# Chunked delta-rule attention followed by a routed mixture of experts

A Trainium2 kernel in raw Bass, and a series of changes to it. Each change is traced through the code, then its result is given.

The kernel takes 2048 tokens in 16 tiles of 128 and works in raw engine programs, one per engine, ordered by counting semaphores. For each tile it normalises, projects, convolves and activates the inputs, turns queries and keys to channel layout, and inverts a triangular matrix per head in doubling levels, with four heads in each of two halves. Matmul results of the inversion go to the PSUM banks `pY` and `pZT`; the scalar engine copies `pY` into `Yst`, `Y5` or `Y6`, and the vector engine merges `pZT` into `Tst`, `T64` and `TiT`. The state `S` is carried from tile to tile, after which come the output projection, a second norm, gate logits and a shared expert. Routing then sorts rows by expert, and the last part runs the routed experts on the sorted rows.

## The inputs

The reference program's inputs, by name, type and shape:

~~~text
L0_attn_hidden_states: float32 [1, 2048, 512]
L0_attn_Wq: float32 [512, 512]
L0_attn_Wk: float32 [512, 512]
L0_attn_Wv: float32 [512, 512]
L0_attn_Wb: float32 [512, 8]
L0_attn_conv_q: float32 [512, 4]
L0_attn_conv_k: float32 [512, 4]
L0_attn_conv_v: float32 [512, 4]
L0_attn_norm_w: float32 [64]
L0_attn_Wo: float32 [512, 512]
L0_ffn_gate_w: float32 [16, 512]
L0_ffn_expert_up_w: float32 [16, 704, 512]
L0_ffn_expert_down_w: float32 [16, 512, 352]
L0_ffn_shared_up_w: float32 [1408, 512]
L0_ffn_shared_down_w: float32 [512, 704]
~~~

## The kernel

This version passes the check below. Parts that the changes do not touch are left out, as marked.

~~~python
from contextlib import ExitStack
import concourse.bass as bass
from concourse import mybir
F32 = mybir.dt.float32
I32 = mybir.dt.int32
ALU = mybir.AluOpType
ACT = mybir.ActivationFunctionType
AX = mybir.AxisListType
P = 128
T, D = 2048, 512
H, DH = 8, 64
NT = T // P
DC = D // P
HH = H // 2
TAPS = 4
HALO = TAPS - 1
LEVELS = 6
E = 16
LN_EPS, L2_EPS, RMS_EPS = 1e-5, 1e-6, 1e-5
I = 352
IC = [P, P, I - 2 * P]
UPW = DC * 2 * I
DNW = len(IC) * D
B = 32
BLOCKS = P // B
T_STARTS = 4
T_SIGNALS = {1: 2, 2: 2, 3: 2, 4: 2, 5: 3, 6: 1}
T_UPDATES = 2 * sum(T_SIGNALS.values())
Y_SIGNALS = {1: 1, 2: 1, 3: 1, 4: 1, 5: 2, 6: 1}
Y_COPIES = 2 * sum(Y_SIGNALS.values())
def through(signals, k, hf, n=None):
    n = signals[k] if n is None else n
    return 2 * sum(signals[i] for i in range(1, k)) + signals[k] * hf + n
class Tile:
    def __init__(self, v, par):
        self.v, self.par = v, par
def wait_tile(eng, sem, tile, per_tile=1, k=None):
    k = per_tile if k is None else k
    eng.wait_ge(sem, tile.v * per_tile + k)
def wait_before(eng, sem, tile, per_tile=1, back=1):
    if isinstance(tile.v, int) and tile.v < back:
        return
    eng.wait_ge(sem, (tile.v - (back - 1)) * per_tile)
class Chain:
    def __init__(self, eng, sem, per_tile):
        self.eng, self.sem, self.n, self.k = eng, sem, per_tile, 0
    def begin(self, tile):
        assert self.k in (0, self.n), (self.k, self.n)
        self.tile, self.k = tile, 0
        self.started = not (isinstance(tile.v, int) and tile.v == 0)
    def done(self, ins):
        ins.then_inc(self.sem, 1)
        self.k += 1
        return self.k
    def wait(self, k=None):
        k = self.k if k is None else k
        if k or self.started:
            self.eng.wait_ge(self.sem, self.tile.v * self.n + k)
# ... lines 59 to 72 left out
def attention(nc, es, x_d, wq_d, wk_d, wv_d, wb_d, cq_d, ck_d, cv_d, nw_d, wo_d, gw_d, wup_d, wdn_d, xall, lg, acc_d, xs_d):
    def sb(name, shape, dt=F32):
        return es.enter_context(nc.sbuf_tensor(name, shape, dt))
    def sem(name):
        return es.enter_context(nc.semaphore(name))
# ... lines 78 to 109 left out
    QT, KT, KBT = ([sb(f"{n}{i}", [P, DC, P]) for i in range(2)] for n in ("QT", "KT", "KBT"))
# ... lines 111 to 117 left out
    S = sb("S", [P, HH * DH])
    R, U = sb("R", [P, 2, HH, DH]), sb("U", [P, 2, HH, DH])
# ... lines 120 to 128 left out
    def bank(name):
        return es.enter_context(nc.psum_tensor(name, [P, D], F32))
# ... lines 131 to 137 left out
    (s_xload, s_wload, s_wo, s_iota, s_const, s_masks, s_wos, s_S0,
     s_stats, s_r1, s_xn, s_xTp, s_xnT, s_proj, s_raw, s_conv, s_sil, s_bp, s_th, s_beta, s_nbeta,
     s_tokp, s_tok, s_sq, s_vb, s_ss, s_rqk, s_knorm, s_back, s_qkT,
     s_D1, s_AT, s_T0, s_PT, s_Y, s_Ys, s_Z, s_T, s_Rp, s_R, s_Up, s_U, s_Op, s_O, s_Sp, s_S,
     s_so, s_ro, s_on, s_oTp, s_oT, s_yp, s_x2, s_r2, s_x2n, s_x2Tp, s_x2nT, s_lgp, s_lg,
     c_dF, c_dD, c_dB, c_aF, c_init) = (sem(n) for n in (
        "x_loaded", "w_loaded", "wo_loaded", "iota_done", "const_done", "masks_done", "wo_scaled", "S_zeroed",
        "ln1_stats", "ln1_rstd", "xn_ready", "xnT_psum", "xnT_ready", "proj_psum", "raw_ready", "conv_done",
        "silu_done", "beta_psum", "tanh_done", "beta_ready", "nbeta_ready",
        "tok_psum", "tok_ready", "tok_squared", "vb_ready", "qk_sums", "qk_rnorm", "qk_normed", "back_psum", "qkT_ready",
        "gram_psum", "AT_ready", "T_started", "PT_ready", "Y_psum", "Y_ready", "Z_psum", "T_updated",
        "R_psum", "R_ready", "U_psum", "U_ready", "O_psum", "O_ready", "S_psum", "S_ready",
        "o_sums", "o_rnorm", "on_ready", "oT_psum", "oT_ready", "y_psum", "x2_ready", "ln2_rstd", "x2n_ready",
        "x2nT_psum", "x2nT_ready", "logit_psum", "logits_ready",
        "dve_front", "dve_delta", "dve_back", "act_front", "init_chain"))
    def heads(ap):
        return ap.rearrange("p (h d) -> p h d", d=DH)
    def mats(ap):
        return ap.rearrange("p (h n) -> p h n", n=P)
    def stack(ap):
        return ap[:, 0:HH * B].rearrange("p (h n) -> p h n", n=B)
    def over_blocks(ap):
        return ap.unsqueeze(2).to_broadcast([P, HH, BLOCKS, B])
    def blocks(ap):
        return ap.rearrange("p h (b n) -> p h b n", n=B)
    def over_heads(ap):
        return ap.unsqueeze(2).to_broadcast([P, H, DH])
    def by_half(buf, hf):
        return buf[:, :].rearrange("p (n f d) -> p f n d", f=2, d=DH)[:, hf]
    def settle(eng):
        eng.nop(nofuse=True)
        eng.wait_ge(s_const, 5)
    def over_mats(ap):
        return ap.unsqueeze(1).to_broadcast([P, HH, P])
    def over_stack(ap):
        return ap.unsqueeze(1).to_broadcast([P, HH, B])
    with nc.Block() as block:
        @block.sync
        def _(sp):
            xv = x_d.rearrange("b (t p) d -> p (b t) d", p=P)
            for g in range(4):
                sp.dma_start(xall[:, 4 * g:4 * g + 4, :], xv[:, 4 * g:4 * g + 4, :]).then_inc(s_xload, 16)
                if g == 0:
                    for i, w in enumerate((wq_d, wk_d, wv_d)):
                        sp.dma_start(w3[:, i], w.rearrange("(c p) n -> p c n", p=P)).then_inc(s_wload, 16)
                    sp.dma_start(wb[:, :, :], wb_d.rearrange("(c p) n -> p c n", p=P)).then_inc(s_wload, 16)
                    for i, w in enumerate((cq_d, ck_d, cv_d)):
                        sp.dma_start(cw[:, DC * i:DC * i + DC, :], w.rearrange("(c p) n -> p c n", p=P))\
# ... lines 186 to 188 left out
            sp.dma_start(wo[:, :, :], wo_d.rearrange("(c p) n -> p c n", p=P)).then_inc(s_wo, 16)
            sp.dma_start(gw[:, :, :], gw_d.rearrange("(c p) n -> p c n", p=P)).then_inc(s_wo, 16)
            sp.dma_start(wsh[:, 0:UPW].rearrange("p (c n) -> p c n", c=DC),
                         wup_d[E].rearrange("(c p) n -> p c n", p=P)).then_inc(s_wsh, 16)
# ... lines 193 to 203 left out
            def step(t, nxt, prev, old):
                if old:
                    wait_tile(sp, s_hacc, old)
                    sp.dma_start(av[old.v], x2r[old.par][:, :]).then_inc(s_st2[old.par], 16)
# ... lines 208 to 211 left out
        def _(pool):
# ... lines 213 to 227 left out
            def rstd1(t):
                wait_tile(pool, s_stats, t)
                wait_before(pool, s_xn, t)
                pool.tensor_tensor(r1[:, :], ve1[:, :], nhalf[:, 0:1], ALU.pow).then_inc(s_r1, 1)
# ... lines 232 to 246 left out
            def o_rnorm(t):
                wait_tile(pool, s_so, t)
                wait_before(pool, s_on, t)
                pool.tensor_tensor(ro[:, :], so[:, :], nhalf[:, 0:H], ALU.pow).then_inc(s_ro, 1)
            def rstd2(t):
                wait_tile(pool, s_x2, t, 2)
                wait_before(pool, s_x2n, t)
                pool.tensor_tensor(r2[:, :], ve2[:, :], nhalf[:, 0:1], ALU.pow).then_inc(s_r2, 1)
            def t64_blocks(t, hf):
                wait_tile(pool, s_T, t, T_UPDATES, through(T_SIGNALS, 4, hf))
                wait_before(pool, s_Z, t, 2 * LEVELS)
                settle(pool)
                for b in range(2):
                    rows = slice(B * b, B * b + B)
                    pool.tensor_copy(T64[hf][rows, :, B * b:B * b + B], Tst[hf][rows, :, :]).then_inc(s_T64, 1)
            pool.wait_ge(s_clear, 2 * 4)
            def step(t, nxt, prev, old):
# ... lines 264 to 277 left out
        def _(act):
            cf = Chain(act, c_aF, 3)
            def xT_copy(t):
                wait_tile(act, s_xTp, t)
                wait_before(act, s_bp, t)
                act.activation(xnT[:, :, :], mats(pF[0][:, :]), ACT.Copy).then_inc(s_xnT, 1)
            def raw_copy(t, i):
                if i == 0:
# ... lines 286 to 294 left out
                wait_tile(act, s_proj, t, 3, i + 1)
                act.activation(raw[:, sec, HALO:], mats(pF[(i + 1) % 2][:, :]), ACT.Copy).then_inc(s_raw, 1)
            def silu(t, i):
                sec = slice(DC * i, DC * i + DC)
                wait_tile(act, s_conv, t, 3 * 4, 4 * i + 4)
                act.activation(sil[:, sec, :], acc[:, sec, :], ACT.Silu).then_inc(s_sil, 1)
            def tanh(t):
                wait_tile(act, s_bp, t)
                wait_before(act, s_beta, t)
                act.activation(th[:, :], pF[0][:, 0:H], ACT.Tanh, scale=0.5).then_inc(s_th, 1)
            def tok_copy(t, i):
                wait_tile(act, s_tokp, t, 3, i + 1)
                wait_before(act, s_knorm, t, 3)
                act.activation(tok[:, i, :], pF[(1, 0)[i]][:, :], ACT.Copy).then_inc(s_tok, 1)
                wait_before(act, s_ss, t, 2)
                act.activation(sq[:, i, :], pF[(1, 0)[i]][:, :], ACT.Square).then_inc(s_sq, 1)
            def back_copy(t, i):
                dst = (QT, KT, KBT)[i][t.par]
                wait_tile(act, s_back, t, 3, i + 1)
                wait_before(act, s_Op, t, back=2)
                act.activation(dst[:, :, :], mats(pF[i % 2][:, :]), ACT.Copy,
                               scale=DH ** -0.5 if i == 0 else 1.0).then_inc(s_qkT, 1)
            def ab_copy(t, hf):
                wait_tile(act, s_D1, t, 2, hf + 1)
                wait_before(act, s_Z, t, 2 * LEVELS)
                wait_before(act, s_T0, t, T_STARTS)
                for b in range(BLOCKS):
                    rows = slice(B * b, B * b + B)
                    act.activation(AB[hf][rows, :, rows], mats(pZ[hf][rows, :])[:, :, rows], ACT.Copy).then_inc(s_AB, 1)
            def a56_copy(t, hf):
                wait_before(act, s_Z, t, 2 * LEVELS)
                for b in (0, 2):
                    rows, cols = slice(B * b, B * b + B), slice(B * b + B, B * b + 2 * B)
                    act.activation(A5[hf][rows, :, cols], mats(pZ[hf][rows, :])[:, :, cols], ACT.Copy).then_inc(s_AT, 1)
                act.activation(A6[hf][:, :, :], mats(pZ[hf][0:DH, :])[:, :, DH:P], ACT.Copy).then_inc(s_AT, 1)
            def y_copy(t, k, hf):
                wait_tile(act, s_Y, t, 2 * LEVELS, 2 * k - 1 + hf)
# ... lines 332 to 335 left out
                if k < 5:
                    act.activation(Yst[hf][:, :, :], stack(pY[hf][:, :]), ACT.Copy).then_inc(s_Ys, 1)
                elif k == 5:
                    for b in (1, 3):
                        rows, cols = slice(B * b, B * b + B), slice(B * (b - 1), B * b)
                        act.activation(Y5[hf][rows, :, cols], stack(pY[hf][rows, :]), ACT.Copy).then_inc(s_Ys, 1)
                else:
                    act.activation(Y6[hf][DH:P, :, :], mats(pY[hf][DH:P, :])[:, :, 0:DH], ACT.Copy)\
                       .then_inc(s_Ys, 1)
            def u_copy(t):
                wait_tile(act, s_Up, t)
                wait_before(act, s_Sp, t)
                act.activation(U[:, :, :, :], pZT[0][:, :].rearrange("p (f n d) -> p f n d", f=2, d=DH), ACT.Copy)\
                   .then_inc(s_U, 1)
            def o_copy(t):
                wait_tile(act, s_Op, t)
                wait_before(act, s_on, t)
                for hf in range(2):
                    o = heads(pZ[hf][:, 0:HH * DH])
                    act.activation(by_half(osb, hf), o, ACT.Copy).then_inc(s_O, 1)
                    act.activation(by_half(osq, hf), o, ACT.Square).then_inc(s_O, 1)
            def oT_copy(t):
                wait_tile(act, s_oTp, t)
                wait_before(act, s_yp, t)
                act.activation(oT[:, :, :], mats(pF[1][:, :]), ACT.Copy).then_inc(s_oT, 1)
            def x2T_copy(t):
                wait_tile(act, s_x2Tp, t)
                wait_before(act, s_lgp, t)
                wait_before(act, s_hu, t)
                act.activation(x2g[:, :, :], mats(pF[0][:, :]), ACT.Copy).then_inc(s_x2nT, 1)
            def keep_x2n(t):
                wait_tile(act, s_x2n, t)
                act.activation(xall[:, t.v, :], x2n[:, :], ACT.Copy).then_inc(s_xkeep, 1)
            def shared_silu(t):
                wait_tile(act, s_hg, t)
                wait_before(act, s_ha, t)
                act.activation(ssg[:, :, :], mats(pZ[0][:, 0:len(IC) * P]), ACT.Silu).then_inc(s_hs, 1)
            def step(t, nxt, prev, old):
                if t:
# ... lines 375 to 416 left out
        def _(pe):
            def xT(t):
                wait_tile(pe, s_xn, t)
                wait_before(pe, s_qkT, t, 3)
                for c in range(DC):
                    mm = pe.transpose(pF[0][:, c * P:(c + 1) * P], xn[:, c * P:(c + 1) * P], ident[:, :])
                mm.then_inc(s_xTp, 1)
            def project(t, i):
                if i == 0:
                    wait_tile(pe, s_xnT, t)
                if i == 2:
                    wait_tile(pe, s_raw, t, 3, 1)
                if i == 1:
                    wait_tile(pe, s_xnT, t)
                for c in range(DC):
                    for k in range(DC):
                        mm = pe.matmul(pF[(i + 1) % 2][:, c * P:(c + 1) * P], w3[:, i, k, c * P:(c + 1) * P],
                                       xnT[:, k, :], start=(k == 0), stop=(k == DC - 1))
                mm.then_inc(s_proj, 1)
            def betas(t):
                wait_tile(pe, s_raw, t, 3, 2)
                for k in range(DC):
                    mm = pe.matmul(pF[0][:, 0:H], xnT[:, k, :], wb[:, k, :], start=(k == 0), stop=(k == DC - 1))
                mm.then_inc(s_bp, 1)
            def to_tokens(t, i):
                wait_tile(pe, s_sil, t, 3, i + 1)
                if i == 0:
                    wait_tile(pe, s_raw, t, 3, 3)
                elif i == 1:
                    wait_tile(pe, s_th, t)
                else:
                    wait_tile(pe, s_sq, t, 2, 1)
                for c in range(DC):
                    mm = pe.transpose(pF[(1, 0, 1)[i]][:, c * P:(c + 1) * P], sil[:, DC * i + c, :], ident[:, :])
                mm.then_inc(s_tokp, 1)
            def to_channels(t, i):
                src = (qn, kn[t.par], nkb)[i]
                wait_tile(pe, s_knorm, t, 3, i + 1)
                if i == 0:
                    wait_tile(pe, s_sq, t, 2, 2)
                elif i == 1:
                    wait_tile(pe, s_vb, t)
                else:
                    wait_tile(pe, s_qkT, t, 3, 1)
                for c in range(DC):
                    mm = pe.transpose(pF[i % 2][:, c * P:(c + 1) * P], src[:, c * P:(c + 1) * P], ident[:, :])
                mm.then_inc(s_back, 1)
            def gram(t, hf):
                if hf == 0:
                    wait_tile(pe, s_qkT, t, 3)
                    wait_before(pe, s_O, t, 4)
                    wait_before(pe, s_S, t)
                q, k, kb = QT[t.par], KT[t.par], KBT[t.par]
                for n in range(HH):
                    rows, cols = slice(DH * hf, DH * hf + DH), slice(n * P, (n + 1) * P)
                    pe.matmul(pZ[hf][:, cols], k[rows, n, :], kb[rows, n, :], start=True, stop=True)
                    mm = pe.matmul(pZT[hf][:, cols], k[rows, n, :], q[rows, n, :], start=True, stop=True)
                mm.then_inc(s_D1, 1)
            def stack_a(t, hf):
                wait_tile(pe, s_AB, t, 2 * BLOCKS, BLOCKS * (hf + 1))
                for n in range(HH):
                    mm = pe.matmul(pY[hf][:, n * B:(n + 1) * B], AB[hf][:, n, :], ident_st[:, :], start=True, stop=True)
                mm.then_inc(s_st, 1)
            def level_y(t, k, hf):
                if k == 1:
                    wait_tile(pe, s_T0, t, T_STARTS, 2 * hf + 2)
                else:
                    wait_tile(pe, s_Ys, t, Y_COPIES, through(Y_SIGNALS, k - 1, hf))
                    wait_tile(pe, s_T, t, T_UPDATES, through(T_SIGNALS, k - 1, hf, 1))
                if k == 5:
                    wait_tile(pe, s_AT, t, 2 * 3, 3 * (hf + 1))
                if k == LEVELS:
                    wait_tile(pe, s_T64, t, 2 * 2, 2 * (hf + 1))
                    settle(pe)
                for n in range(HH):
                    if k < LEVELS:
                        mm = pe.matmul(pY[hf][:, n * B:(n + 1) * B], (AB if k < 5 else A5)[hf][:, n, :],
                                       Tst[hf][:, n, :], start=True, stop=True)
                    else:
                        mm = pe.matmul(pY[hf][DH:P, n * P:n * P + DH], A6[hf][:, n, :], T64[hf][:, n, :],
                                       start=True, stop=True)
                mm.then_inc(s_Y, 1)
            def level_z(t, k, hf):
                wait_tile(pe, s_Ys, t, Y_COPIES, through(Y_SIGNALS, k, hf))
                if k == 1:
                    wait_tile(pe, s_PT, t, 2, hf + 1)
                else:
                    wait_tile(pe, s_T, t, T_UPDATES, through(T_SIGNALS, k - 1, hf))
                if k == LEVELS:
                    settle(pe)
                for n in range(HH):
                    if k < 5:
                        mm = pe.matmul(pZT[hf][:, n * B:(n + 1) * B], TiT[hf][:, n, :], Yst[hf][:, n, :],
                                       start=True, stop=True)
                    elif k == 5:
                        lo = HH * 2 * B + n * B
                        pe.matmul(pZT[hf][:, lo:lo + B], TiT[hf][:, n, :], Y5[hf][:, n, 0:B], start=True, stop=True)
                        mm = pe.matmul(pZT[hf][:, n * 2 * B:(n + 1) * 2 * B].rearrange("p (g m) -> p g m", g=2),
                                       Y5[hf][:, n, :],
                                       TiT[hf][:, n, :].rearrange("p (g o m) -> p g o m", g=2, o=2)[:, :, 1],
                                       start=True, stop=True)
                    else:
                        mm = pe.matmul(pZT[hf][0:DH, n * P + DH:(n + 1) * P], Y6[hf][DH:P, n, :],
                                       TiT[hf][DH:P, n, DH:P], start=True, stop=True)
                mm.then_inc(s_Z, 1)
            def state_out(t):
                wait_tile(pe, s_Ys, t, Y_COPIES)
                if isinstance(t.v, int) and t.v == 0:
                    pe.wait_ge(s_S0, 1)
                else:
                    wait_before(pe, s_S, t)
                for hf in range(2):
                    rows = slice(DH * hf, DH * hf + DH)
                    for n in range(HH):
                        mm = pe.matmul(pY[hf][:, n * DH:(n + 1) * DH], KBT[t.par][rows, n, :],
                                       S[rows, n * DH:(n + 1) * DH], start=True, stop=True)
                    mm.then_inc(s_Rp, 1)
            def solve(t):
                wait_tile(pe, s_T, t, T_UPDATES)
                for hf in range(2):
                    wait_tile(pe, s_R, t, 2, hf + 1)
                    for n in range(HH):
                        mm = pe.matmul(pZT[0][:, (HH * hf + n) * DH:(HH * hf + n + 1) * DH], TiT[hf][:, n, :],
                                       R[:, hf, n, :], start=True, stop=True)
                mm.then_inc(s_Up, 1)
            def outputs(t, old):
                wait_tile(pe, s_U, t)
                if old:
                    wait_tile(pe, s_ha, old)
                for hf in range(2):
                    rows = slice(DH * hf, DH * hf + DH)
                    for n in range(HH):
                        o = pZ[hf][:, n * DH:(n + 1) * DH]
# ... lines 550 to 559 left out
            def oT_turn(t, nxt):
                wait_tile(pe, s_on, t)
                wait_before(pe, s_lg, t)
                if nxt:
                    wait_tile(pe, s_raw, nxt, 3, 3)
                for c in range(DC):
                    mm = pe.transpose(pF[1][:, c * P:(c + 1) * P], on[:, c * P:(c + 1) * P], ident[:, :])
                mm.then_inc(s_oTp, 1)
            def out_proj(t, nxt):
# ... lines 569 to 575 left out
                for k in range(DC):
                    mm = pe.matmul(pF[0][:, :], oT[:, k, :], wo[:, k, :], start=(k == 0), stop=(k == DC - 1))
                mm.then_inc(s_yp, 1)
            def x2T(t, nxt):
                wait_tile(pe, s_x2n, t)
                if nxt:
                    wait_tile(pe, s_sq, nxt, 2, 2)
                for c in range(DC):
                    mm = pe.transpose(pF[0][:, c * P:(c + 1) * P], x2n[:, c * P:(c + 1) * P], ident[:, :])
                mm.then_inc(s_x2Tp, 1)
            def gate(t, nxt):
                wait_tile(pe, s_x2nT, t)
                if nxt:
                    wait_tile(pe, s_vb, nxt)
                for k in range(DC):
                    mm = pe.matmul(pF[1][:, 0:E], x2g[:, k, :], gw[:, k, :], start=(k == 0), stop=(k == DC - 1))
                mm.then_inc(s_lgp, 1)
            def shared_up(t, part):
                if isinstance(t.v, int) and t.v == 0:
                    pe.wait_ge(s_wsh, 3 * 16)
                for c in range(len(IC)):
                    for k in range(DC):
                        lo = 2 * I * k + I * part + P * c
                        mm = pe.matmul(pZ[part][:, c * P:(c + 1) * P], wsh[:, lo:lo + P], x2g[:, k, :],
                                       start=(k == 0), stop=(k == DC - 1))
                mm.then_inc((s_hg, s_hu)[part], 1)
            def shared_gate(t, cur, prev):
                wait_tile(pe, s_x2nT, t)
                if cur:
                    wait_tile(pe, s_AT, cur, 2 * 3, 3)
                elif prev:
                    wait_tile(pe, s_O, prev, 4)
                shared_up(t, 0)
            def shared_ups(t, cur):
                if cur:
                    wait_tile(pe, s_AT, cur, 2 * 3)
                wait_before(pe, s_ha, t)
                shared_up(t, 1)
            def shared_down(t, newer):
                wait_tile(pe, s_ha, t)
                if newer:
                    wait_tile(pe, s_x2nT, newer)
                for c in range(len(IC)):
                    mm = pe.matmul(pF[0][:, :], sa[0:IC[c], c, :], wsh[0:IC[c], UPW + D * c:UPW + D * (c + 1)],
                                   start=(c == 0), stop=(c == len(IC) - 1))
                mm.then_inc(s_hd, 1)
# ... lines 622 to 682 left out
            def to_tokens_q(nxt, prev):
                if prev:
                    wait_tile(pe, s_oT, prev)
                to_tokens(nxt, 0)
            def to_tokens_k(nxt, prev):
                if prev:
                    wait_tile(pe, s_x2, prev, 2, 1)
                to_tokens(nxt, 1)
            run_tiles(pe, step)
        @block.vector
        def _(dve):
# ... lines 694 to 702 left out
            for b in range(BLOCKS):
                rows = slice(B * b, B * b + B)
                dve.tensor_copy(dist_st[rows, :], dist_lo[rows, rows]).then_inc(c_init, 1)
                dve.tensor_copy(ident_st[rows, :], ident[rows, rows]).then_inc(c_init, 1)
                n += 2
            for src, dst, width in ((dist_st, m_lo, B), (dist_up, m_up, P)):
# ... lines 709 to 727 left out
            def ln1_stats(t):
                fr.begin(t)
                if isinstance(t.v, int) and t.v < 2:
                    dve.wait_ge(s_xload, 16 if t.v == 0 else 4 * 16)
                fr.wait(0)
                wait_before(dve, s_xn, t)
# ... lines 734 to 739 left out
                wait_before(dve, s_r1, t)
                dve.tensor_scalar(ve1[:, :], mv1[:, 1:2], LN_EPS, None, ALU.add).then_inc(s_stats, 1)
            def make_xn(t):
                wait_tile(dve, s_r1, t)
                wait_before(dve, s_xTp, t)
                dve.tensor_scalar(xn[:, :], xall[:, t.v, :], mv1[:, 0:1], r1[:, 0:1], ALU.subtract, ALU.mult)\
                   .then_inc(s_xn, 1)
# ... lines 747 to 765 left out
            def betas(t):
                wait_tile(dve, s_th, t)
                wait_before(dve, s_knorm, t, 3)
                wait_before(dve, s_vb, t)
                dve.tensor_scalar(nbeta[:, :], th[:, :], -0.5, -0.5, ALU.mult, ALU.add)\
                   .then_inc(s_nbeta, 1)
                dve.tensor_scalar(beta[:, :], th[:, :], 0.5, 0.5, ALU.mult, ALU.add).then_inc(s_beta, 1)
            def sums(t, i):
                wait_tile(dve, s_sq, t, 2, i + 1)
                wait_before(dve, s_rqk, t)
                a = fr.done(dve.tensor_reduce(ss[:, H * i:H * i + H], heads(sq[:, i, :]), AX.X, ALU.add))
                fr.wait(a)
                dve.tensor_scalar(ss[:, H * i:H * i + H], ss[:, H * i:H * i + H], L2_EPS, None, ALU.add)\
                   .then_inc(s_ss, 1)
            def make_vb(t):
                wait_tile(dve, s_tokp, t, 3, 3)
                wait_tile(dve, s_beta, t)
                wait_before(dve, s_R, t, 2, back=2)
                dve.tensor_tensor(heads(vb[t.par][:, :]), heads(pF[1][:, :]), over_heads(beta[:, :]), ALU.mult)\
                   .then_inc(s_vb, 1)
            def start_t(t, hf):
# ... lines 787 to 791 left out
                if hf == 0:
                    wait_before(dve, s_T, t, T_UPDATES)
                a = de.done(dve.tensor_copy(TiT[hf][:, :, :], over_mats(ident[:, :])))
                b = de.done(dve.tensor_copy(Tst[hf][:, :, :], ident_st[:, :].unsqueeze(1).to_broadcast([P, HH, B])))
                wait_tile(dve, s_D1, t, 2, hf + 1)
                dve.tensor_tensor(PT[hf][:, :, :], mats(pZT[hf][:, :]), over_mats(causal[:, :]), ALU.mult)\
                   .then_inc(s_PT, 1)
                de.wait(b)
                wait_tile(dve, s_AB, t, 2 * BLOCKS, BLOCKS * (hf + 1))
                settle(dve)
                dve.copy_predicated(TiT[hf][:, :, :], over_mats(m_up[:, 0, :]), AB[hf][:, :, :]).then_inc(s_T0, 1)
                wait_tile(dve, s_st, t, 2, hf + 1)
                settle(dve)
                dve.copy_predicated(Tst[hf][:, :, :], over_stack(m_lo[:, 0, :]), stack(pY[hf][:, :])).then_inc(s_T0, 1)
            def update_t(t, k, hf):
                wait_tile(dve, s_Z, t, 2 * LEVELS, 2 * k - 1 + hf)
                if k == 1:
                    wait_tile(dve, s_T0, t, T_STARTS, 2 * hf + 2)
                else:
                    wait_tile(dve, s_T, t, T_UPDATES, through(T_SIGNALS, k - 1, hf))
                if k < 5:
                    settle(dve)
                    dve.copy_predicated(Tst[hf][:, :, :], over_stack(m_lo[:, k, :]), stack(pZT[hf][:, :]))\
                       .then_inc(s_T, 1)
                    a = de.done(dve.transpose(ZTs[hf][:, :, :].rearrange("p h n -> p (h n)"), pZT[hf][:, 0:HH * B]))
                    de.wait(a)
                    settle(dve)
                    dve.copy_predicated(blocks(TiT[hf][:, :, :]),
                                        blocks(m_up[:, k:k + 1, :]).to_broadcast([P, HH, BLOCKS, B]),
                                        over_blocks(ZTs[hf][:, :, :])).then_inc(s_T, 1)
                elif k == 5:
                    wait_tile(dve, s_T64, t, 2 * 2, 2 * (hf + 1))
                    dve.tensor_copy(T64[hf][B:2 * B, :, 0:B], stack(pZT[hf][B:2 * B, HH * 2 * B:])).then_inc(s_T, 1)
                    for g in range(2):
                        rows = slice(DH * g, DH * g + B)
                        dve.tensor_copy(TiT[hf][rows, :, DH * g + B:DH * g + 2 * B],
                                        pZT[hf][rows, 0:HH * 2 * B].rearrange("p (h g m) -> p h g m", g=2, m=B)[:, :, g])\
                           .then_inc(s_T, 1)
                else:
                    dve.tensor_copy(TiT[hf][0:DH, :, DH:P], mats(pZT[hf][0:DH, :])[:, :, DH:P]).then_inc(s_T, 1)
            def make_r(t):
                wait_tile(dve, s_vb, t)
                wait_before(dve, s_Up, t)
                for hf in range(2):
                    wait_tile(dve, s_Rp, t, 2, hf + 1)
                    dve.tensor_tensor(R[:, hf], heads(pY[hf][:, 0:HH * DH]), by_half(vb[t.par], hf), ALU.add)\
                       .then_inc(s_R, 1)
            def update_s(t):
                wait_tile(dve, s_Sp, t)
                wait_before(dve, s_S, t)
                if isinstance(t.v, int) and t.v == 0:
                    dve.wait_ge(s_S0, 1)
                dve.tensor_tensor(S[:, :], S[:, :], pZT[1][:, 0:HH * DH], ALU.add).then_inc(s_S, 1)
            def o_sums(t):
                wait_tile(dve, s_O, t, 4)
                wait_before(dve, s_ro, t)
                ba.begin(t)
                a = ba.done(dve.tensor_reduce(so[:, :], heads(osq[:, :]), AX.X, ALU.add))
                ba.wait(a)
                dve.tensor_scalar(so[:, :], so[:, :], 1.0 / DH, RMS_EPS, ALU.mult, ALU.add).then_inc(s_so, 1)
            def make_on(t):
                wait_tile(dve, s_ro, t)
                wait_before(dve, s_oTp, t)
                dve.tensor_tensor(heads(on[:, :]), heads(osb[:, :]), over_heads(ro[:, :]), ALU.mult).then_inc(s_on, 1)
            def make_x2(t):
                wait_tile(dve, s_yp, t)
                if not (isinstance(t.v, int) and t.v < 2):
                    dve.wait_ge(s_st2[t.par], (t.v - t.par) * 8)
                dve.tensor_tensor(x2r[t.par][:, :], xall[:, t.v, :], pF[0][:, :], ALU.add).then_inc(s_x2, 1)
                wait_tile(dve, s_x2, t, 2, 1)
                settle(dve)
# ... lines 863 to 868 left out
                wait_before(dve, s_r2, t)
                dve.tensor_scalar(ve2[:, :], mv2[:, 1:2], LN_EPS, None, ALU.add).then_inc(s_x2, 1)
            def make_x2n(t):
                wait_tile(dve, s_r2, t)
                wait_before(dve, s_x2Tp, t)
                wait_before(dve, s_xkeep, t)
                dve.tensor_scalar(x2n[:, :], x2r[t.par][:, :], mv2[:, 0:1], r2[:, 0:1], ALU.subtract, ALU.mult)\
                   .then_inc(s_x2n, 1)
            def shared_gated(t):
                wait_tile(dve, s_hs, t)
                wait_tile(dve, s_hu, t)
                wait_before(dve, s_hd, t)
                dve.tensor_tensor(sa[:, :, :], ssg[:, :, :], mats(pZ[1][:, 0:len(IC) * P]), ALU.mult).then_inc(s_ha, 1)
            def shared_add(t):
                wait_tile(dve, s_hd, t)
                dve.tensor_tensor(x2r[t.par][:, :], x2r[t.par][:, :], pF[0][:, :], ALU.add).then_inc(s_hacc, 1)
            def logits(t):
                wait_tile(dve, s_lgp, t)
                dve.tensor_copy(lg[:, t.v, :], pF[1][:, 0:E]).then_inc(s_lg, 1)
            def step(t, nxt, prev, old):
                if nxt:
# ... lines 890 to 929 left out
G, TOPG, K = 4, 2, 4
NE = E + 2
NQ = 80
assert NQ == K * T // P + E
NS = 3
def routing(nc, es, lg, wsel, pos, qslot, qexp, tiles_to):
    def sb(name, shape, dt=F32):
        return es.enter_context(nc.sbuf_tensor(name, shape, dt))
# ... lines 938 to 948 left out
    pre = es.enter_context(nc.psum_tensor("pre", [P, NT * E], F32))
    tot = es.enter_context(nc.psum_tensor("tot", [P, NT * E], F32))
    s_z, s_e, s_d, s_k, s_sel, s_cnt = (es.enter_context(nc.semaphore(n)) for n in (
        "z_ready", "exp_done", "route_chain", "route_consts", "sel_ready", "counts_psum"))
    def over(ap, n):
        return ap.unsqueeze(2).to_broadcast([P, NT, n])
    with nc.Block() as block:
        @block.scalar
        def _(act):
            act.wait_ge(s_z, 1)
            act.activation(z[:, :, :], z[:, :, :], ACT.Exp).then_inc(s_e, 1)
        @block.gpsimd
        def _(pool):
            pool.memset(before[:, :], 1.0).then_inc(s_k, 1)
            pool.memset(ones[:, :], 1.0).then_inc(s_k, 1)
            pool.iota(qi[:, :], pattern=[[1, NQ]], base=0, channel_multiplier=0,
                      allow_small_or_imprecise_dtypes=True).then_inc(s_k, 1)
            pool.wait_ge(s_k, 3)
            pool.affine_select(out=before[:, :], in_=before[:, :], compare_op=ALU.is_gt, fill=0.0,
                               base=0, pattern=[[1, P]], channel_multiplier=-1).then_inc(s_k, 1)
        @block.tensor
        def _(pe):
            pe.wait_ge(s_k, 4)
            pe.wait_ge(s_sel, 1)
            flat = sel[:, :, :].rearrange("p t e -> p (t e)")
            pe.matmul(pre[:, :], before[:, :], flat, start=True, stop=True).then_inc(s_cnt, 1)
            pe.matmul(tot[:, :], ones[:, :], flat, start=True, stop=True).then_inc(s_cnt, 1)
        @block.vector
        def _(dve):
            n = [0]
            def link(ins):
                ins.then_inc(s_d, 1)
                n[0] += 1
                dve.wait_ge(s_d, n[0])
# ... lines 983 to 1054 left out
def experts(nc, es, wup_d, wdn_d, xs_d, ys_d, acc_d, xall, wsel, pos, qslot, qexp, tiles_to, out):
    N = 512
    NG = T // N
    TPG = N // P
    def sb(name, shape, dt=F32):
        return es.enter_context(nc.sbuf_tensor(name, shape, dt))
    def sem(name):
        return es.enter_context(nc.semaphore(name))
# ... lines 1063 to 1074 left out
    def bank(n):
        return es.enter_context(nc.psum_tensor(n, [P, N], F32))
# ... lines 1077 to 1091 left out
    DNF = TPG * NG // 2
    def wup(slot, k):
        return w[:, slot, 2 * I * k:2 * I * (k + 1)]
    def wdn(slot, c):
        return w[:, slot, UPW + D * c:UPW + D * (c + 1)]
# ... lines 1097 to 1105 left out
    def first(q):
        return isinstance(q, int) and q == 0
    def last(q):
        return isinstance(q, int) and q >= NQ - 1
    def end(q):
        return isinstance(q, int) and q == NQ
    def wait_pos(eng, s, value):
        if not (isinstance(value, int) and value <= 0):
            eng.wait_ge(s, value)
    with nc.Block() as block:
# ... lines 1116 to 1126 left out
            def body(q, par):
                if not (isinstance(q, int) and q >= NQ - 2):
                    sp.wait_ge(s_xTp, q + 1)
                    sp.dma_start(xs[par][:, :], xv[q + 2]).then_inc(s_xl[par], 16)
                if not first(q):
                    sp.wait_ge(s_y, q)
                    sp.dma_start(yv[q - 1], y[1 - par][:, :]).then_inc(s_ys[1 - par], 16)
# ... lines 1134 to 1140 left out
        def _(pool):
            def load(s, expert):
                b = s % NS
                pool.dma_start(w[:, b, 0:UPW].rearrange("p (c n) -> p c n", c=DC),
                               wup_d[expert].rearrange("(c p) n -> p c n", p=P)).then_inc(s_w, 16)
                pool.dma_start(w[:, b, UPW:UPW + 2 * D].rearrange("p (c n) -> p c n", c=2),
                               wdn_d[expert, 0:2 * P, :].rearrange("(c p) n -> p c n", p=P)).then_inc(s_w, 16)
                pool.dma_start(w[0:IC[2], b, UPW + 2 * D:UPW + DNW], wdn_d[expert, 2 * P:I, :]).then_inc(s_w, 16)
# ... lines 1149 to 1153 left out
            for i in range(NT):
                for j in range(K):
                    pool.indirect_dma_start(out=xs_d[:, :], out_offset=bass.IndirectOffsetOnAxis(
                        ap=pos[:, i, j:j + 1], axis=0), in_=xall[:, i, :], in_offset=None).then_inc(s_scat, 16)
                if i in (1, 3):
                    s = (i + 1) // 2
                    pool.wait_ge(s_w, 48 * s)
                    load(s, s - 1)
            for s in range(NS, NE):
# ... lines 1163 to 1165 left out
                else:
                    done = pool.value_load(tiles_to[0:1, s - NS - 1:s - NS], min_val=1, max_val=NQ)
                    pool.wait_ge(s_yp, done)
                    pool.nop(nofuse=True)
                    pool.wait_ge(s_id, 2)
# ... lines 1171 to 1195 left out
            def turned_rows(q, par):
                act.wait_ge(s_xTp, q + 1)
                wait_pos(act, s_up, q - 1)
                act.activation(xsT[par][:, :, :], pX[:, :].rearrange("p (c n) -> p c n", c=DC), ACT.Copy)\
                   .then_inc(s_xT, 1)
# ... lines 1201 to 1224 left out
        def _(dve):
            comb = [0]
            def gated(gr, c):
                u, m = len(IC) * gr + c, IC[c]
                if c == 0:
                    wait_pos(dve, s_sdn, TPG * (gr - 1))
                dve.wait_ge(s_ssg, u + 1)
                dve.tensor_tensor(sa[gr % 2][0:m, c, :], ssg[u % 2][0:m, :], pU[u % 2][0:m, :], ALU.mult)\
                   .then_inc(s_sa, 1)
            def accumulate(gr, i):
                j = TPG * gr + i
                dve.wait_ge(s_sdn, j + 1)
                dve.wait_ge(s_accl, 16 * (gr + 1))
                dve.tensor_tensor(acc[:, j, :], acc[:, j, :], pD[i][:, :], ALU.add).then_inc(s_sacc, 1)
            def combine(i):
                dve.wait_ge(s_gath[i % 2], 16 * K * (i // 2 + 1))
# ... lines 1241 to 1268 left out
            def body(q, par):
                if not end(q):
                    dve.wait_ge(s_g, q + 1)
                    dve.wait_ge(s_up, q + 1)
                    wait_pos(dve, s_aTp, q)
                    dve.tensor_tensor(a[:, :], g[:, :], pU[0][:, 0:I], ALU.mult).then_inc(s_a, 1)
# ... lines 1275 to 1314 left out
            def turn_rows(q, par):
                pe.wait_ge(s_xl[par], (q - par) * 8 + 16)
                wait_pos(pe, s_xT, q)
                for c in range(DC):
                    mm = pe.transpose(pX[:, c * P:(c + 1) * P], xs[par][:, c * P:(c + 1) * P], ident[:, :])
                mm.then_inc(s_xTp, 1)
# ... lines 1321 to 1367 left out
def program(nc, x, wq, wk, wv, wb, cq, ck, cv, nw, wo, gw, wup, wdn, out):
    with ExitStack() as es:
        xall = es.enter_context(nc.sbuf_tensor("xall", [P, NT, D], F32))
        lg = es.enter_context(nc.sbuf_tensor("lg", [P, NT, E], F32))
        wsel = es.enter_context(nc.sbuf_tensor("wsel", [P, NT, K], F32))
        pos = es.enter_context(nc.sbuf_tensor("pos", [P, NT, K], I32))
        qslot = es.enter_context(nc.sbuf_tensor("qslot", [1, NQ], I32))
        qexp = es.enter_context(nc.sbuf_tensor("qexp", [1, NQ], I32))
        tiles_to = es.enter_context(nc.sbuf_tensor("tiles_to", [1, E], I32))
        xs_d = nc.dram_tensor("slot_rows", (NQ * P, D), F32, kind="Internal").ap()
        acc_d = nc.dram_tensor("partial_sums", (T, D), F32, kind="Internal").ap()
        ys_d = nc.dram_tensor("slot_results", (NQ * P, D), F32, kind="Internal").ap()
# ... lines 1380 to 1385 left out
_INS = ['L0_attn_hidden_states', 'L0_attn_Wq', 'L0_attn_Wk', 'L0_attn_Wv', 'L0_attn_Wb', 'L0_attn_conv_q',
        'L0_attn_conv_k', 'L0_attn_conv_v', 'L0_attn_norm_w', 'L0_attn_Wo']
def kernel(**inputs):
# ... lines 1389 to 1400 left out
    for n, a in laid.items():
        a = np.ascontiguousarray(a)
        arrays[f"in_{n}"] = a
        args.append(nc.dram_tensor(f"in_{n}", a.shape, mybir.dt.from_np(a.dtype), kind="ExternalInput").ap())
    args.append(nc.dram_tensor("out_0", (1, T, D), F32, kind="ExternalOutput").ap())
# ... lines 1406 to 1409 left out
~~~

## The check

Each version is built for the chip and then run in the instruction-level simulator with its race detector on. The run must end, and the outputs must be finite and agree with the reference within bounds. A version can fail by a data race (a PSUM bank conflict among them), a semaphore race, a deadlock, NaN or inf, wrong values, a read of memory that it has not written, or a refusal by the build. The simulator fills memory that was never written with NaN and refuses most reads of bytes that still belong to an earlier tile.

## Change 1, to the kernel above

~~~diff
--- before.py
+++ after.py
@@ -155,7 +155,11 @@
     def mats(ap):
         return ap.rearrange("p (h n) -> p h n", n=P)
     def stack(ap):
-        return ap[:, 0:HH * B].rearrange("p (h n) -> p h n", n=B)
+        return ap.rearrange("p (h n) -> p h n", n=P)[:, :, 0:B]
+    def repeated(ap, times=BLOCKS):
+        return ap.unsqueeze(1).to_broadcast([ap.shape[0], times, ap.shape[1]])
+    def in_turn(ap, n=B):
+        return ap.rearrange("p (r n) -> p r n", n=n)
     def over_blocks(ap):
         return ap.unsqueeze(2).to_broadcast([P, HH, BLOCKS, B])
     def blocks(ap):
@@ -436,7 +440,8 @@
             def betas(t):
                 wait_tile(pe, s_raw, t, 3, 2)
                 for k in range(DC):
-                    mm = pe.matmul(pF[0][:, 0:H], xnT[:, k, :], wb[:, k, :], start=(k == 0), stop=(k == DC - 1))
+                    mm = pe.matmul(in_turn(pF[0][:, 0:P], H), xnT[:, k, :], repeated(wb[:, k, :], P // H),
+                                   start=(k == 0), stop=(k == DC - 1))
                 mm.then_inc(s_bp, 1)
             def to_tokens(t, i):
                 wait_tile(pe, s_sil, t, 3, i + 1)
@@ -475,7 +480,8 @@
             def stack_a(t, hf):
                 wait_tile(pe, s_AB, t, 2 * BLOCKS, BLOCKS * (hf + 1))
                 for n in range(HH):
-                    mm = pe.matmul(pY[hf][:, n * B:(n + 1) * B], AB[hf][:, n, :], ident_st[:, :], start=True, stop=True)
+                    mm = pe.matmul(in_turn(pY[hf][:, n * P:(n + 1) * P]), AB[hf][:, n, :], repeated(ident_st[:, :]),
+                                   start=True, stop=True)
                 mm.then_inc(s_st, 1)
             def level_y(t, k, hf):
                 if k == 1:
@@ -490,8 +496,8 @@
                     settle(pe)
                 for n in range(HH):
                     if k < LEVELS:
-                        mm = pe.matmul(pY[hf][:, n * B:(n + 1) * B], (AB if k < 5 else A5)[hf][:, n, :],
-                                       Tst[hf][:, n, :], start=True, stop=True)
+                        mm = pe.matmul(in_turn(pY[hf][:, n * P:(n + 1) * P]), (AB if k < 5 else A5)[hf][:, n, :],
+                                       repeated(Tst[hf][:, n, :]), start=True, stop=True)
                     else:
                         mm = pe.matmul(pY[hf][DH:P, n * P:n * P + DH], A6[hf][:, n, :], T64[hf][:, n, :],
                                        start=True, stop=True)
@@ -506,12 +512,12 @@
                     settle(pe)
                 for n in range(HH):
                     if k < 5:
-                        mm = pe.matmul(pZT[hf][:, n * B:(n + 1) * B], TiT[hf][:, n, :], Yst[hf][:, n, :],
+                        mm = pe.matmul(in_turn(pZT[hf][:, n * P:(n + 1) * P]), TiT[hf][:, n, :], repeated(Yst[hf][:, n, :]),
                                        start=True, stop=True)
                     elif k == 5:
-                        lo = HH * 2 * B + n * B
-                        pe.matmul(pZT[hf][:, lo:lo + B], TiT[hf][:, n, :], Y5[hf][:, n, 0:B], start=True, stop=True)
-                        mm = pe.matmul(pZT[hf][:, n * 2 * B:(n + 1) * 2 * B].rearrange("p (g m) -> p g m", g=2),
+                        pe.matmul(in_turn(pZT[hf][:, n * P:n * P + 2 * B]), TiT[hf][:, n, :],
+                                  repeated(Y5[hf][:, n, 0:B], 2), start=True, stop=True)
+                        mm = pe.matmul(in_turn(pZT[hf][:, n * P + 2 * B:(n + 1) * P]),
                                        Y5[hf][:, n, :],
                                        TiT[hf][:, n, :].rearrange("p (g o m) -> p g o m", g=2, o=2)[:, :, 1],
                                        start=True, stop=True)
@@ -528,8 +534,8 @@
                 for hf in range(2):
                     rows = slice(DH * hf, DH * hf + DH)
                     for n in range(HH):
-                        mm = pe.matmul(pY[hf][:, n * DH:(n + 1) * DH], KBT[t.par][rows, n, :],
-                                       S[rows, n * DH:(n + 1) * DH], start=True, stop=True)
+                        mm = pe.matmul(in_turn(pY[hf][:, n * P:(n + 1) * P], DH), KBT[t.par][rows, n, :],
+                                       repeated(S[rows, n * DH:(n + 1) * DH], 2), start=True, stop=True)
                     mm.then_inc(s_Rp, 1)
             def solve(t):
                 wait_tile(pe, s_T, t, T_UPDATES)
@@ -588,7 +594,8 @@
                 if nxt:
                     wait_tile(pe, s_vb, nxt)
                 for k in range(DC):
-                    mm = pe.matmul(pF[1][:, 0:E], x2g[:, k, :], gw[:, k, :], start=(k == 0), stop=(k == DC - 1))
+                    mm = pe.matmul(in_turn(pF[1][:, 0:P], E), x2g[:, k, :], repeated(gw[:, k, :], P // E),
+                                   start=(k == 0), stop=(k == DC - 1))
                 mm.then_inc(s_lgp, 1)
             def shared_up(t, part):
                 if isinstance(t.v, int) and t.v == 0:
@@ -813,7 +820,7 @@
                     settle(dve)
                     dve.copy_predicated(Tst[hf][:, :, :], over_stack(m_lo[:, k, :]), stack(pZT[hf][:, :]))\
                        .then_inc(s_T, 1)
-                    a = de.done(dve.transpose(ZTs[hf][:, :, :].rearrange("p h n -> p (h n)"), pZT[hf][:, 0:HH * B]))
+                    a = de.done(dve.transpose(ZTs[hf][:, :, :], stack(pZT[hf][:, :])))
                     de.wait(a)
                     settle(dve)
                     dve.copy_predicated(blocks(TiT[hf][:, :, :]),
@@ -821,11 +828,11 @@
                                         over_blocks(ZTs[hf][:, :, :])).then_inc(s_T, 1)
                 elif k == 5:
                     wait_tile(dve, s_T64, t, 2 * 2, 2 * (hf + 1))
-                    dve.tensor_copy(T64[hf][B:2 * B, :, 0:B], stack(pZT[hf][B:2 * B, HH * 2 * B:])).then_inc(s_T, 1)
+                    dve.tensor_copy(T64[hf][B:2 * B, :, 0:B], stack(pZT[hf][B:2 * B, :])).then_inc(s_T, 1)
                     for g in range(2):
                         rows = slice(DH * g, DH * g + B)
                         dve.tensor_copy(TiT[hf][rows, :, DH * g + B:DH * g + 2 * B],
-                                        pZT[hf][rows, 0:HH * 2 * B].rearrange("p (h g m) -> p h g m", g=2, m=B)[:, :, g])\
+                                        mats(pZT[hf][rows, :])[:, :, (2 + g) * B:(3 + g) * B])\
                            .then_inc(s_T, 1)
                 else:
                     dve.tensor_copy(TiT[hf][0:DH, :, DH:P], mats(pZT[hf][0:DH, :])[:, :, DH:P]).then_inc(s_T, 1)
@@ -834,7 +841,7 @@
                 wait_before(dve, s_Up, t)
                 for hf in range(2):
                     wait_tile(dve, s_Rp, t, 2, hf + 1)
-                    dve.tensor_tensor(R[:, hf], heads(pY[hf][:, 0:HH * DH]), by_half(vb[t.par], hf), ALU.add)\
+                    dve.tensor_tensor(R[:, hf], mats(pY[hf][:, :])[:, :, 0:DH], by_half(vb[t.par], hf), ALU.add)\
                        .then_inc(s_R, 1)
             def update_s(t):
                 wait_tile(dve, s_Sp, t)
~~~

The change repeats the moving operand of several narrow matmuls to widen their outputs, gives each delta-rule head `P` PSUM columns, and moves the readers to that stride. Two things are to be checked: whether every reader of `pY` and `pZT` takes each head from columns its matmul wrote, and whether `dve.transpose` on three-dimensional operands puts each head's transposed 32×32 blocks where `over_blocks(ZTs[hf])` expects them.

`stack_a` and levels one to five of `level_y` fill 128 columns from `n * P` with four copies of 32; `stack` reads `[:, :, 0:B]` at stride `P`, the first copy. Level six writes `pY[hf][DH:P, n * P:n * P + DH]`, and `y_copy` reads `0:DH` on those rows. `state_out` writes two 64-column copies per head, and `make_r` takes the first. In `pZT`, levels one to four match `stack`. At level five columns 128n to 128n+63 hold the `Y5[hf][:, n, 0:B]` product twice, and 128n+64+32g holds block g, which `(2 + g) * B:(3 + g) * B` names. Level six writes and reads `DH:P` of each head. Every head is read where it was written.

Per partition, `stack(pZT[hf][:, :])` lists four runs of 32, one per head, and `ZTs[hf]` lists four runs of 32. The Trainium skill (VectorE: DVE Perf Modes) states that this transpose handles 32×32 blocks independently, so each block is one head's. `over_blocks` keeps the head index and repeats its 32 columns over `BLOCKS`, so each head merges its own block.

Verdict: it passes the check.

Result: the version passed the check.

## Change 2, on top of change 1

~~~diff
--- before.py
+++ after.py
@@ -440,8 +440,7 @@
             def betas(t):
                 wait_tile(pe, s_raw, t, 3, 2)
                 for k in range(DC):
-                    mm = pe.matmul(in_turn(pF[0][:, 0:P], H), xnT[:, k, :], repeated(wb[:, k, :], P // H),
-                                   start=(k == 0), stop=(k == DC - 1))
+                    mm = pe.matmul(pF[0][:, 0:H], xnT[:, k, :], wb[:, k, :], start=(k == 0), stop=(k == DC - 1))
                 mm.then_inc(s_bp, 1)
             def to_tokens(t, i):
                 wait_tile(pe, s_sil, t, 3, i + 1)
~~~

The change makes the matmuls in the tensor engine's `betas` write `H` columns of `pF[0]` once, in place of repeated copies across `P` columns. Two things are to be checked: whether every read of this result, in `tanh` above all, stays within `pF[0][:, 0:H]`, and whether the `start` and `stop` flags still accumulate all `DC` products in those columns.

The result of the tensor engine's `betas` is signalled by `s_bp`. `tanh` waits with `wait_tile(act, s_bp, t)` and reads `pF[0][:, 0:H]`, 8 columns, into `th`. The vector engine's `betas` then forms `nbeta` and `beta` from `th` and does not touch the bank. The next matmuls into `pF[0]` for these tokens are `to_tokens` with `i` = 1, which wait on `s_th` and write all 512 columns before `tok_copy` reads them. Columns 8 to 127 of the betas result have no reader, and the 8 that are read are the 8 written.

The four matmuls, `DC` = 4, all name `pF[0][:, 0:H]`, with `start=(k == 0), stop=(k == DC - 1)`. The Trainium skill (PSUM — Partial Sum Buffer) states that the first-matmul flag clears the bank's written bits and overwrites, while a later matmul without it adds where the bit is set. So k = 0 overwrites the 8 columns and k = 1 to 3 add to them.

`wait_tile(pe, s_raw, t, 3, 2)` still holds the group until the raw copy of section 1 has read `pF[0]`. `th` receives the full sum.

Verdict: it passes the check.

Result: the version passed the check.

## Change 3, on top of change 1

~~~diff
--- before.py
+++ after.py
@@ -594,8 +594,7 @@
                 if nxt:
                     wait_tile(pe, s_vb, nxt)
                 for k in range(DC):
-                    mm = pe.matmul(in_turn(pF[1][:, 0:P], E), x2g[:, k, :], repeated(gw[:, k, :], P // E),
-                                   start=(k == 0), stop=(k == DC - 1))
+                    mm = pe.matmul(pF[1][:, 0:E], x2g[:, k, :], gw[:, k, :], start=(k == 0), stop=(k == DC - 1))
                 mm.then_inc(s_lgp, 1)
             def shared_up(t, part):
                 if isinstance(t.v, int) and t.v == 0:
~~~

The change makes the matmuls in `gate` write `E` columns of `pF[1]` once, in place of repeated copies across `P` columns. Two things are to be checked: whether the copy in `logits` reads only columns of `pF[1]` that `gate` writes, and whether the waits on `s_x2nT` and `s_vb` still order these writes after the earlier use of `pF[1]`.

`gate` writes `pF[1][:, 0:E]`, 16 columns, in four matmuls with `start=(k == 0), stop=(k == DC - 1)`: the first overwrites and the other three add to the same columns. The last one increments `s_lgp`. `logits` waits with `wait_tile(dve, s_lgp, t)` and copies `pF[1][:, 0:E]` into `lg[:, t.v, :]`. The 16 columns read are the 16 written.

With a next tile, `pF[1]` last held its tokens from `to_tokens` with `i` = 2, which `make_vb` reads before it increments `s_vb`. `wait_tile(pe, s_vb, nxt)` puts the first gate matmul after that read. The earlier read of that bank by `tok_copy` with `i` = 0 is behind `wait_tile(pe, s_sq, t, 2, 1)` in `to_tokens`.

`wait_tile(pe, s_x2nT, t)` waits for `x2T_copy`, which fills `x2g`, the stationary operand. Its chain runs back through `s_x2Tp`, `s_x2n`, `s_r2`, `s_x2` and `s_yp` to `out_proj`, whose matmuls take the `oT` that `oT_copy` drew from `pF[1]`. Both waits hold back the whole instruction whatever its width, so 16 columns are ordered by the same lines.

Verdict: it passes the check.

Result: the version passed the check.
